# A change to a kernel

A Trainium2 kernel in raw Bass. Each change is traced through the code before it is run; then its result is given, and at the end why.

## The inputs

From the reference program:

~~~python
kernel_name = 'mk_macaron_d1_jaxref_r2_974712'
_drawn_inputs = setup_inputs
def setup_inputs(seed: int=0):
    np.random.seed(seed)
    _w = jnp.asarray
    def _L0_attn_setup():
        import jax, jax.numpy as jnp
        import numpy as np
        B, S, DIM, H = (2, 1024, 512, 16)
        D = DIM // H
        def _xavier(key, shape):
            a = float(np.sqrt(6.0 / (shape[0] + shape[1])))
            return jax.random.uniform(key, shape, minval=-a, maxval=a, dtype=jnp.float32)
        def _split_heads(t):
            b, s, _ = t.shape
            return t.reshape(b, s, H, D).transpose(0, 2, 1, 3).reshape(b * H, s, D)
        key = jax.random.key(seed)
        ks = jax.random.split(key, 8)
        x = jax.random.normal(ks[0], (B, S, DIM), dtype=jnp.float32)
        Wq = _xavier(ks[1], (DIM, DIM))
        Wk = _xavier(ks[2], (DIM, DIM))
        Wv = _xavier(ks[3], (DIM, DIM))
        Wo = _xavier(ks[4], (DIM, DIM))
        bq = jax.random.normal(ks[5], (DIM,), dtype=jnp.float32) * 0.02
        bk = jax.random.normal(ks[6], (DIM,), dtype=jnp.float32) * 0.02
        bv = jax.random.normal(ks[7], (DIM,), dtype=jnp.float32) * 0.02
        bo = jnp.zeros((DIM,), dtype=jnp.float32)
        return {'x': x, 'Wq': Wq, 'bq': bq, 'Wk': Wk, 'bk': bk, 'Wv': Wv, 'bv': bv, 'Wo': Wo, 'bo': bo}
    _L0_attn_in = _L0_attn_setup()
    def _L0_ffn_setup():
        import jax, jax.numpy as jnp
        import numpy as np
        B, S, D, E, H, K = (64, 1024, 512, 32, 2048, 8)
        key = jax.random.key(seed)
        k0, k1, k2, k3 = jax.random.split(key, 4)
        x = jax.random.normal(k0, (B, S, D), jnp.float32)
        gate_w = jax.random.normal(k1, (E, D), jnp.float32) * (1.0 / np.sqrt(D))
        gate_b = jnp.zeros((E,), jnp.float32)
        w1 = jax.random.normal(k2, (E, D + 1, H), jnp.float32) * (1.0 / np.sqrt(D + 1))
        w2 = jax.random.normal(k3, (E, H + 1, D), jnp.float32) * (1.0 / np.sqrt(H + 1))
        return {'x': x, 'gate_w': gate_w, 'gate_b': gate_b, 'w1': w1, 'w2': w2}
    _L0_ffn_in = _L0_ffn_setup()
    _d = {'L0_attn_x': _L0_attn_in['x'], 'L0_attn_Wq': _L0_attn_in['Wq'], 'L0_attn_bq': _L0_attn_in['bq'], 'L0_attn_Wk': _L0_attn_in['Wk'], 'L0_attn_bk': _L0_attn_in['bk'], 'L0_attn_Wv': _L0_attn_in['Wv'], 'L0_attn_bv': _L0_attn_in['bv'], 'L0_attn_Wo': _L0_attn_in['Wo'], 'L0_attn_bo': _L0_attn_in['bo'], 'L0_ffn_gate_w': _L0_ffn_in['gate_w'], 'L0_ffn_gate_b': _L0_ffn_in['gate_b'], 'L0_ffn_w1': _L0_ffn_in['w1'], 'L0_ffn_w2': _L0_ffn_in['w2']}
    _x0 = _d['L0_attn_x']
    _d['L0_attn_x'] = jax.random.normal(jax.random.fold_in(jax.random.key(seed), 1), (8, 1024, 512), dtype=_x0.dtype)
    del _x0
    return _d
def setup_inputs(seed=0):
    import zlib
    import numpy as np
    out = dict(_drawn_inputs(seed))
    spreads = {'L0_attn_bo': (0.0, 0.1), 'L0_ffn_gate_b': (0.0, 2.0)}
    factors = {'L0_attn_bq': 64.0, 'L0_attn_bk': 64.0, 'L0_attn_bv': 2.881}
    for name, (base, spread) in spreads.items():
        noise = np.random.default_rng([zlib.crc32(name.encode()), seed]).standard_normal(out[name].shape)
        drawn = base * np.exp(spread * noise) if base else spread * noise
        out[name] = jnp.asarray(drawn.astype(out[name].dtype))
    for name, factor in factors.items():
        out[name] = (out[name] * factor).astype(out[name].dtype)
    return out
~~~

## The kernel

This version passes the check below. Parts that the changes do not touch are left out, as marked.

~~~python
import concourse.bass as bass
from concourse import mybir
from contextlib import ExitStack
class Engine:
    def __init__(self, eng):
        self.eng, self.met = eng, {}
    def wait_ge(self, sem, value):
        if value > self.met.get(id(sem), 0):
            self.eng.wait_ge(sem, value)
            self.met[id(sem)] = value
    def dma_start(self, out, in_):
        return self.eng.dma_start(out, in_)
def macaron_block(nc, x, Wq, bq, Wk, bk, Wv, bv, Wo, bo, gate_w, gate_b, w1, w2, out):
    F = mybir.dt.float32
# ... lines 15 to 18 left out
    B, S, D, E, H = 8, 1024, 512, 32, 2048
    NT = B * S // 128
    LOWEST = -3.4028234663852886e38
# ... lines 22 to 32 stand in the diff
        SIZE = 57040
        CUT = 38272
        big = ctx.enter_context(nc.sbuf_tensor("big", [128, CUT], F))
        big2 = ctx.enter_context(nc.sbuf_tensor("big2", [128, SIZE - CUT], F))
        base = nc.sbuf_base - 4 * SIZE
        ps = ctx.enter_context(nc.psum_tensor("ps", [128, 8, 512], F))
        def sem(name):
            return ctx.enter_context(nc.semaphore(name))
# ... lines 41 to 47 left out
        SLOT = 4096
        w_at = 4 * SLOT
        xg_at = w_at + 3 * SLOT
        a = Area(xg_at + SLOT)
        m_at = a.at
        M = [a.take(2048).rearrange("p (h t) -> p h t", h=2) for _ in range(2)]
# ... lines 54 to 56 left out
        O = a.take(1024).rearrange("p (g n) -> p g n", g=2)
# ... lines 58 to 60 left out
        tri_at = a.at
# ... lines 62 to 68 stand in the diff
        os_at = a.at
        OS = [a.take(512) for _ in range(8)]
        hid_at = a.at
# ... lines 72 to 75 left out
        xs_at = a.at
        a.take(2048)
        oc_at = a.at
        a.take(2048)
        MT = a.take(256).rearrange("p (c e) -> p c e", c=8)
        assert a.at <= SIZE
        def at(p, n):
            t = Area(p)
            return t.take(n)
# ... lines 85 to 94 left out
        KH, KL, ATH, ATL = (halves(f"s{i}", wo_at + 512 * i, 512) for i in range(4))
# ... lines 96 to 104 left out
        X1 = [s.take(512) for _ in range(4)]
        PB = [s.take(1536).rearrange("p (u n) -> p u n", u=3) for _ in range(2)]
        X2, AT = s.take(512), s.take(512)
# ... lines 108 to 111 left out
        L = [at(xs_at, 1024), s.take(1024)]
        assert s.at == 4 * SLOT
        n3 = Area(hid_at)
        NX = 13
        XN3 = [n3.take(512) for _ in range(NX)]
# ... lines 117 to 125 left out
        XT4 = [at(p, 2048).rearrange("p (k t) -> p k t", k=4) for p in (wo_at, hid_at, ht_at)]
# ... lines 127 to 135 stand in the diff
        RS = [SM[:, 52 + i:53 + i] for i in range(4)]
        NHALF = SM[:, 56:57]
        GB = SM[:, 57:58]
        HALF = SM[:, 58:59]
        T8 = SM[:, 64:72]
        NMX = SM[:, 72:73]
        SUM = SM[:, 73:74]
        NM = [SM[:, 76 + i:77 + i] for i in range(2)]
        RSUM = SM[:, 74:75]
        DEN = SM[:, 80:96]
        RDEN = SM[:, 96:112]
        MVG = [SM[:, 112 + 8 * i:120 + 8 * i].rearrange("p (t m) -> p t m", m=2) for i in range(2)]
# ... lines 148 to 196 stand in the diff
            before[g] = max((h for h in range(g) if slot_of(h) == slot_of(g)), default=None)
# ... lines 198 to 216 left out
        def mm(o, l, r, start, stop):
            return nc.tensor.matmul(o, l, r, start=start, stop=stop, skip_group_check=True)
# ... lines 219 to 222 left out
        def tt(o, p, q, op):
            return nc.vector.tensor_tensor(o, p, q, op)
# ... lines 225 to 237 left out
        def select_pool(pool):
            pool.wait_ge(s_ht0, 4)
            nc.gpsimd.memset(SEL, 0.0).then_inc(s_selc, 1)
            for q in range(4):
                for v in range(4):
                    pool.wait_ge(s_selc, 1 + 4 * q + v)
                    nc.gpsimd.affine_select(out=SEL[:, 0:284], in_=SEL[:, 0:284], compare_op=ALU.not_equal, fill=1.0,
                                            base=28 + v - 1024 * q - 256 * v, pattern=[[-1, 284]],
                                            channel_multiplier=32).then_inc(s_selc, 1)
        def hidden_pool(pool, p):
# ... lines 248 to 251 left out
            else:
                pool.wait_ge(s_mtok, 16)
            for v in range(4):
# ... lines 255 to 261 stand in the diff
            act.wait_ge(s_cst, 7)
            nc.scalar.copy(UPTO, TRI).then_inc(s_tri, 1)
            nc.scalar.activation(AFTER, TRI, ACT.Identity, scale=-1.0, bias=1.0).then_inc(s_tri, 1)
        def topk_max(dve, e):
            R_ = quad(e % 8)
            if e < 8:
# ... lines 268 to 287 stand in the diff
            W = M[m][R_, b // 4, :]
            dve.wait_ge(s_exp, e + 1)
            nc.vector.reciprocal(RSUM[R_, :], SUM[R_, :]).then_inc(s_rsum, 1)
# ... lines 291 to 293 left out
        def merge_transpose_pe(pe, e, k):
# ... lines 295 to 297 left out
            for c in range(8):
                t = nc.tensor.transpose(ps[:, k, 32 * c:32 * c + 32],
                                        M[m][q:q + 32, b // 4, 128 * c:128 * c + 128], IDN[q:q + 32, q:q + 32])
            t.then_inc(s_mtr, 1)
# ... lines 302 to 309 stand in the diff
            pe.wait_ge(s_mt, e + 1)
# ... lines 311 to 325 left out
        def merge_end_dve(dve, e, k):
# ... lines 327 to 329 left out
            nc.vector.tensor_reduce(
                MG[:, :, 0:256].rearrange("p k (e b) -> p k e b", b=8)[:, :, :, e % 8],
                ps[:, k, :].rearrange("p (k q e) -> p k e q", k=4, q=4), AX.X, ALU.add).then_inc(s_mg, 1)
# ... lines 333 to 339 stand in the diff
                load_x(g)
# ... lines 341 to 390 left out
        def gate_act(act):
            act.wait_ge(s_gwT, 1)
            nc.scalar.copy(GT, ps[:, 0, 0:128].rearrange("p (k e) -> p k e", k=4)).then_inc(s_gt, 1)
            for g in range(-2, NG + 5):
                for j in range(4):
# ... lines 396 to 402 left out
                    if 0 <= g + 1 < NG:
                        h = g + 1
                        act.wait_ge(s_nm4, h + 1)
                        nc.scalar.activation(XLA[h % NX4][:, j, :], XLA[h % NX4][:, j, :], ACT.Identity,
                                             bias=NMG[h % 2][:, j:j + 1],
                                             scale=RSG[h % 2][:, j:j + 1]).then_inc(s_norm, 1)
                if 0 <= g - 1 < NG:
                    h = g - 1
# ... lines 411 to 417 stand in the diff
                for b in batch(g, 4):
# ... lines 419 to 469 left out
        def load_chunk(sp, g):
            e, part = (g // 4) % E, g % 4
            slot = slot_of(g)
            if part < 2:
                src = w1[e, 0:512, :].rearrange("(p k) n -> p k n", k=4)[:, 2 * part:2 * part + 2, :]
                dst = ring[slot].rearrange("p (k n) -> p k n", k=2)
            else:
                src = w2[e, 0:2048, :].rearrange("(j c i) n -> c j (i n)", j=4, i=4)[:, 2 * part - 4:2 * part - 2, :]
                dst = ring[slot].rearrange("p (j n) -> p j n", j=2)
            if before[g] is not None:
                sp.wait_ge(s_used, before[g] + 1)
            sp.dma_start(dst, src).then_inc(d_ring[slot], 16)
# ... lines 482 to 501 left out
        def load_xg(sp, h):
            sp.wait_ge(s_mtok, 4)
# ... lines 504 to 512 stand in the diff
                load_weight(sp, 1)
                load_xg(sp, 0)
                load_xg(sp, 1)
                load_weight(sp, 2)
# ... lines 517 to 527 stand in the diff
            for e in range(E):
                x, g = E * p + e, 4 * (E * p + e)
# ... lines 530 to 558 left out
                for j in range(4):
# ... lines 560 to 565 left out
                    if j % 2 == 1:
# ... lines 567 to 574 stand in the diff
            if p == 0:
# ... lines 576 to 604 left out
        def experts_dve(dve, p):
            dve.wait_ge(s_ht0, 4 * p + 4)
            for e in range(E):
# ... lines 608 to 615 left out
                if p == 0 and e == 0:
                    weights_dve(dve)
# ... lines 618 to 629 stand in the diff
            dve.wait_ge(d_b2, 64 * p + 64)
            for h in range(2):
                tt(O[:, h, :], ps[:, 6 + h, :], B2, ALU.add).then_inc(s_o, 1)
        def weights_pe(pe):
            for m in range(4):
                pe.wait_ge(d_wst[m % 2], 16 * (m // 2 + 1))
                for kt in range(4):
# ... lines 637 to 639 left out
                    for o in range(4):
                        t = nc.tensor.transpose(ps[:, 2 + u % 2, 128 * o:128 * o + 128],
# ... lines 642 to 648 stand in the diff
        def weights_act(act):
# ... lines 650 to 704 left out
        def ahead_dve(dve, t):
# ... lines 706 to 710 left out
            nc.vector.tensor_scalar(PST[t % 2][:, 2, :], ps[:, 2 + q % 2, :], STD[:, t:t + 1], None,
                                    ALU.mult).then_inc(s_ped, 1)
# ... lines 713 to 724 stand in the diff
                dve.wait_ge(s_och, h + 1)
                tt(OCL[h], ps[:, 4 + h, :].rearrange("p (k t) -> p k t", k=4), OCH[h].bitcast(F),
# ... lines 727 to 733 stand in the diff
            for h in range(2):
                act.wait_ge(s_ocT, h + 1)
                nc.scalar.copy(OCH[h], ps[:, 4 + h, :].rearrange("p (k t) -> p k t", k=4)).then_inc(s_och, 1)
# ... lines 737 to 758 left out
        def attention_sp(sp):
# ... lines 760 to 781 left out
            for n in range(-2, NT + 2):
                if 4 <= n + 3 < NT:
                    sp.wait_ge(s_x2, n)
# ... lines 785 to 794 stand in the diff
                m = n + 2
                if 0 <= m < NT and m % 8 == 7 and m // 8 + 2 < B:
                    sp.wait_ge(s_c, m + 1)
                    load_m(m // 8 + 2)
                if n == 1:
                    sp.wait_ge(s_ow, 6)
                    for g in range(4 * E, 4 * E + 3):
                        load_chunk(sp, g)
# ... lines 803 to 825 stand in the diff
                outer_pe(pe, v)
            pe.wait_ge(s_tri, 2)
            pe.wait_ge(s_wol, 1)
            for n in range(-2, NT + 9):
                live = 0 <= n < NT
                nxt = 0 <= n + 1 < NT
# ... lines 832 to 845 left out
                if live and c < 7:
# ... lines 847 to 852 left out
                    for g in range(4):
                        for r in range(4):
                            at_ = 128 * g + 32 * r
                            t = mm(ps[32 * r:32 * r + 32, 3, 32 * g:32 * g + 32], PB[i][:, 1, at_:at_ + 32],
                                   PB[i][:, 2, at_:at_ + 32], True, True)
                    t.then_inc(s_kv, 1)
# ... lines 859 to 865 stand in the diff
                            R_ = slice(32 * r, 32 * r + 32)
                            t = mm(ps[:, 4 + r, 128 * g:128 * g + 128], h4(KT)[R_, g, :], h4(QT)[R_, g, :], True, True)
# ... lines 868 to 885 left out
                if 0 <= n - 2 < NT:
# ... lines 887 to 889 left out
                    pe.wait_ge(s_L3, logged(n - 2))
                    transpose4(1, XN3[(n - 2) % NX]).then_inc(s_g3T, 1)
                m = n + 2
# ... lines 893 to 898 stand in the diff
                    for u in range(4):
                        t = mm(ps[:, 4 + u, :], MS[b % 2][32 * u:32 * u + 32, 128 * (m % 8):128 * (m % 8) + 128],
# ... lines 901 to 940 left out
        def attention_act(act):
            center_act(act)
            act.wait_ge(s_xsl, NT)
# ... lines 944 to 954 stand in the diff
                    nc.scalar.copy(KT, ps[:, 0, :]).then_inc(s_kt, 1)
                    act.wait_ge(s_qtT, n + 1)
# ... lines 957 to 978 stand in the diff
                    nc.scalar.copy(XT3[(n - 2) % 4], ps[:, 1, :].rearrange("p (k t) -> p k t", k=4)).then_inc(s_xt3, 1)
                if live:
                    act.wait_ge(s_av, n + 1)
                    act.wait_ge(s_atl, n)
                    nc.scalar.copy(AT, ps[:, 3, :]).then_inc(s_at, 1)
# ... lines 984 to 996 stand in the diff
                    act.wait_ge(s_lg3, m // 4 + 1)
                    act.wait_ge(s_wt, 8 + m // 8 - 3)
# ... lines 999 to 1006 left out
        def attention_dve(dve):
# ... lines 1008 to 1021 stand in the diff
                c = n % 8
                gb, done = divmod(n - 10, 8)
                m = n + 1
                if nxt:
# ... lines 1026 to 1036 stand in the diff
                    if c:
                        dve.wait_ge(s_kva, kvs(n))
# ... lines 1039 to 1049 stand in the diff
                        dve.wait_ge(s_S, 4 * n + r + 1)
                        tt(h4(ST[:, r, :]), h4(ps[:, 4 + r, :]), TRI.unsqueeze(1).broadcast_to([128, 4, 128]),
                           ALU.mult).then_inc(s_st, 1)
                if 0 <= n - 1 < NT:
                    m = n - 1
                    dve.wait_ge(s_op, m + 1)
# ... lines 1056 to 1082 stand in the diff
                    topk_mask(dve, 8 + gb)
                if n >= 10 and done == 1:
                    topk_weights(dve, 8 + gb)
                if n >= 10 and done == 4:
# ... lines 1087 to 1196 stand in the diff
            sp = Engine(eng)
            gate_sp(sp)
# ... lines 1199 to 1204 stand in the diff
            consts_pool(pool)
            gate_pool(pool)
            keybias_pool(pool)
            hidden_pool(pool, 0)
# ... lines 1209 to 1217 stand in the diff
            consts_act(act)
# ... lines 1219 to 1255 left out
~~~

## The check

Each version is built for the chip and then run in the instruction-level simulator with its race detector on. The run must end, and the outputs must be finite and agree with the reference within bounds. A version can fail by a data race, a semaphore race, a deadlock, NaN or inf, wrong values, a read of memory that it has not written, or a refusal by the build. The simulator fills memory that was never written with NaN and refuses most reads of bytes that still belong to an earlier tile.

## Change 1, to the kernel above

~~~diff
--- before.py
+++ after.py
@@ -22,11 +22,9 @@
     EPS = 1e-5
     xtd = nc.dram_tensor("xt_scratch", (B * S // 512, 128, 4, 512), F).ap()
     pd = nc.dram_tensor("p_scratch", (NT, 128, 3, D), F).ap()
-    XW = D + E
-    xmd = nc.dram_tensor("x2_weight_scratch", (B * S, XW), F).ap()
+    x2d = nc.dram_tensor("x2_scratch", (B, S, D), F).ap()
     xs = x.rearrange("b (c p) d -> (b c) p d", p=128)
-    x2s = xmd.rearrange("(n p) d -> n p d", p=128)
-    outr = out.rearrange("b s d -> (b s) d")
+    x2s = x2d.rearrange("b (c p) d -> (b c) p d", p=128)
     outs = out.rearrange("b (c p) d -> (b c) p d", p=128)
     ctx = ExitStack()
     with ctx:
@@ -62,7 +60,6 @@
         a.take(256)
         GT = a.take(128).rearrange("p (k e) -> p k e", k=4)
         BK, BO = a.take(512), a.take(512)
-        sm_at = a.at
         SM = a.take(384)
         wo_at = a.at
         WO = a.take(2048).rearrange("p (k n) -> p k n", k=4)
@@ -127,9 +124,9 @@
         XLA = [at(p, 2048).rearrange("p (t d) -> p t d", t=4) for p in (*range(w_at, m_at, 2048), os_at, os_at + 2048)]
         NX4 = len(XLA)
         TILES = [[XLA[n // 4][:, n % 4, :] for n in range(4 * NX4)], XN3]
-        XS = [at(wo_at + XW * i, XW) for i in range(11)] + [at(xs_at + XW * i, XW) for i in range(5)]
-        PICK, RANK = M[0][:, 0, :], M[0][:, 1, :]
-        WT = [BK[:, 32 * i:32 * i + 32] for i in range(16)]
+        FX = [at(p, 2048).rearrange("p (r n) -> p r n", r=4)
+              for p in (*range(0, w_at, 2048), os_at, os_at + 2048, wo_at, m_at, xs_at, oc_at, w_at, w_at + 2048)]
+        assert len(FX) == NT // 4
         ST6 = [SM[:, 8 * i:8 * i + 6] for i in range(4)]
         MV = [SM[:, 32 + 4 * i:34 + 4 * i] for i in range(4)]
         VE = [SM[:, 48 + i:49 + i] for i in range(4)]
@@ -148,49 +145,48 @@
         VEG, RSG, NMG = ([SM[:, p + 4 * i:p + 4 + 4 * i] for i in range(2)] for p in (128, 136, 144))
         STD = SM[:, 160:224]
         BVT = SM[:, 224:228]
-        ROW0 = [SM[:, 232 + h:233 + h] for h in range(2)]
-        NONE = SM[:, 240:248]
-        EARLIER = SM[:, 256:384]
-        IDX = nc.alloc_sbuf_tensor_at("idx", [128, 16], mybir.dt.uint32, offset=base + 4 * (sm_at + 160))[:, :]
+        SX2 = [SM[:, 228 + i:229 + i] for i in range(2)]
+        SQ2 = [SM[:, 230 + i:231 + i] for i in range(2)]
+        SX1 = [SM[:, 6 + 8 * i:7 + 8 * i] for i in range(2)]
+        SQ1 = [SM[:, 22 + 8 * i:23 + 8 * i] for i in range(2)]
         NG = NT // 4
         def sem(name):
             return ctx.enter_context(nc.semaphore(name))
         def sems(name, n):
             return [sem(f"{name}{i}") for i in range(n)]
-        d_gw, d_bias, d_b1, d_b2 = (sem(n) for n in ("d_gw", "d_bias", "d_b1", "d_b2"))
+        d_gw, d_gb, d_bias, d_b1, d_b2 = (sem(n) for n in ("d_gw", "d_gb", "d_bias", "d_b1", "d_b2"))
         d_xg, d_ring, d_wst = sems("d_xg", NX4), sems("d_ring", 8), sems("d_wst", 2)
         d_xts, d_xgl, d_pst = sems("d_xts", 3), sems("d_xgl", 2), sems("d_pst", 2)
         d_os, d_ms, d_pb = sems("d_os", 2), sems("d_ms", 2), sems("d_pb", 4)
         d_x1, d_x2 = sems("d_x1", 4), sems("d_x2", 2)
-        d_mt, d_pick, d_fs = sem("d_mt"), sems("d_pick", 2), sem("d_fs")
-        s_rank, s_cnt, s_own, s_twt = (sem(n) for n in ("s_rank", "s_cnt", "s_own", "s_twt"))
+        d_fl, d_fs = sems("d_fl", 3), sem("d_fs")
         s_cst, s_selc, s_tri, s_gwT, s_gt, s_bk, s_ht0 = (sem(n) for n in (
             "s_cst", "s_selc", "s_tri", "s_gwT", "s_gt", "s_bk", "s_ht0"))
         s_bst4, s_bag4, s_ve4, s_std, s_rs4, s_nm4, s_norm, s_tp4, s_xt4a, s_xt4d, s_lg4, s_L4 = (sem(n) for n in (
             "s_bst4", "s_bag4", "s_ve4", "s_std", "s_rs4", "s_nm4", "s_norm", "s_tp4", "s_xt4a", "s_xt4d", "s_lg4",
             "s_L4"))
-        s_top, s_exp, s_rsum, s_wt, s_mtr, s_mt, s_mtok, s_pr3, s_mend, s_mg = (
-            sem(n) for n in ("s_top", "s_exp", "s_rsum", "s_wt", "s_mtr", "s_mt", "s_mtok",
+        s_max, s_rep, s_nmx, s_ne, s_exp, s_rsum, s_wt, s_mtr, s_mt, s_mtok, s_pr3, s_mend, s_mg = (
+            sem(n) for n in ("s_max", "s_rep", "s_nmx", "s_ne", "s_exp", "s_rsum", "s_wt", "s_mtr", "s_mt", "s_mtok",
                              "s_pr3", "s_mend", "s_mg"))
         s_used, s_hg, s_htT, s_ht, s_pt, s_sel, s_o = (sem(n) for n in (
             "s_used", "s_hg", "s_htT", "s_ht", "s_pt", "s_sel", "s_o"))
         s_wT, s_wth, s_wtl, s_bo, s_bo2, s_xsh, s_xsl, s_pu, s_pea, s_ped = (sem(n) for n in (
             "s_wT", "s_wth", "s_wtl", "s_bo", "s_bo2", "s_xsh", "s_xsl", "s_pu", "s_pea", "s_ped"))
-        s_oc, s_ocT, s_och, s_ocl, s_ow, s_os = (sem(n) for n in (
-            "s_oc", "s_ocT", "s_och", "s_ocl", "s_ow", "s_os"))
-        s_c, s_x1, s_tk, s_tq, s_tv, s_x1st, s_x1ag, s_x1ve, s_x1rs, s_x1b = (sem(n) for n in (
-            "s_c", "s_x1", "s_tk", "s_tq", "s_tv", "s_x1st", "s_x1ag", "s_x1ve", "s_x1rs", "s_x1b"))
-        s_kb, s_qe, s_ke, s_v, s_ktT, s_kt, s_qtT, s_qt, s_S, s_st, s_av, s_at = (sem(n) for n in (
-            "s_kb", "s_qe", "s_ke", "s_v", "s_ktT", "s_kt", "s_qtT", "s_qt", "s_S", "s_st", "s_av", "s_at"))
+        s_ost, s_oag, s_oc, s_ocT, s_och, s_ocl, s_ow, s_os = (sem(n) for n in (
+            "s_ost", "s_oag", "s_oc", "s_ocT", "s_och", "s_ocl", "s_ow", "s_os"))
+        s_c, s_x1, s_tk, s_tq, s_tv, s_x1sq, s_x1ve, s_x1rs, s_x1b = (sem(n) for n in (
+            "s_c", "s_x1", "s_tk", "s_tq", "s_tv", "s_x1sq", "s_x1ve", "s_x1rs", "s_x1b"))
+        s_eb, s_qb, s_qe, s_ke, s_v, s_ktT, s_kt, s_qtT, s_qt, s_S, s_st, s_av, s_at = (sem(n) for n in (
+            "s_eb", "s_qb", "s_qe", "s_ke", "s_v", "s_ktT", "s_kt", "s_qtT", "s_qt", "s_S", "s_st", "s_av", "s_at"))
         s_kh, s_kl, s_after, s_ath, s_atl, s_woh, s_wol = (sem(n) for n in (
             "s_kh", "s_kl", "s_after", "s_ath", "s_atl", "s_woh", "s_wol"))
         s_upto, s_pr, s_red, s_rcp, s_qn, s_kv, s_kva, s_nm = (sem(n) for n in (
             "s_upto", "s_pr", "s_red", "s_rcp", "s_qn", "s_kv", "s_kva", "s_nm"))
-        s_op, s_x2, s_x2st, s_x2ag, s_x2ve, s_x2rs, s_x2n, s_g3T, s_xt3, s_lg3, s_L3, s_fin, s_fout = (
-            sem(n) for n in ("s_op", "s_x2", "s_x2st", "s_x2ag", "s_x2ve", "s_x2rs", "s_x2n", "s_g3T", "s_xt3", "s_lg3",
+        s_op, s_x2, s_x2sq, s_x2ve, s_x2rs, s_x2n, s_g3T, s_xt3, s_lg3, s_L3, s_fin, s_fout = (
+            sem(n) for n in ("s_op", "s_x2", "s_x2sq", "s_x2ve", "s_x2rs", "s_x2n", "s_g3T", "s_xt3", "s_lg3",
                              "s_L3", "s_fin", "s_fout"))
         def slot_of(g):
-            return g % 4 if g < 4 * E else (4, 5, 6, 7, 2, 0, 1, 3)[g % 8]
+            return g % 4 if g < 4 * E else 4 + g % 4
         turn, turns = {}, [0] * 8
         before = {}
         for g in range(8 * E):
@@ -255,7 +251,7 @@
                 pool.wait_ge(s_ht0, 4 * p + v)
                 nc.gpsimd.memset(HT[v], 0.0).then_inc(s_ht0, 1)
         def keybias_pool(pool):
-            pool.wait_ge(d_bias, 16 * 11)
+            pool.wait_ge(d_bias, 16 * 7)
             pool.wait_ge(s_rs4, NG)
             nc.gpsimd.tensor_tensor(BK, BK, BQ, ALU.add).then_inc(s_bk, 1)
         def consts_act(act):
@@ -268,20 +264,21 @@
                 dve.wait_ge(s_L4, 2 * e + 2)
             else:
                 dve.wait_ge(s_L3, 8 * (e - 8) + 8)
-            nc.vector.max(T8[R_, :], L[e // 8][R_, :]).then_inc(s_top, 1)
+            nc.vector.max(T8[R_, :], L[e // 8][R_, :]).then_inc(s_max, 1)
         def topk_replace(dve, e):
             R_, b, m = quad(e % 8), e % 8, e // 8
-            dve.wait_ge(s_top, 4 * e + 1)
-            nc.vector.match_replace(M[m][R_, b // 4, :], T8[R_, :], L[e // 8][R_, :], LOWEST).then_inc(s_top, 1)
-            nc.vector.tensor_scalar(NMX[R_, :], T8[R_, 0:1], -1.0, None, ALU.mult).then_inc(s_top, 1)
+            dve.wait_ge(s_max, e + 1)
+            nc.vector.match_replace(M[m][R_, b // 4, :], T8[R_, :], L[e // 8][R_, :], LOWEST).then_inc(s_rep, 1)
+            nc.vector.tensor_scalar(NMX[R_, :], T8[R_, 0:1], -1.0, None, ALU.mult).then_inc(s_nmx, 1)
         def topk_mask(dve, e):
             R_, b, m = quad(e % 8), e % 8, e // 8
             W = M[m][R_, b // 4, :]
-            dve.wait_ge(s_top, 4 * e + 2)
-            tt(W, L[e // 8][R_, :], W, ALU.not_equal).then_inc(s_top, 1)
+            dve.wait_ge(s_rep, e + 1)
+            tt(W, L[e // 8][R_, :], W, ALU.not_equal).then_inc(s_ne, 1)
         def topk_exp(act, e):
             R_ = quad(e % 8)
-            act.wait_ge(s_top, 4 * e + 4)
+            act.wait_ge(s_nmx, e + 1)
+            act.wait_ge(s_ne, e + 1)
             nc.scalar.activation(L[e // 8][R_, :], L[e // 8][R_, :], ACT.Exp, bias=NMX[R_, :], accum_out=SUM[R_, :]).then_inc(s_exp, 1)
         def topk_weights(dve, e):
             R_, b, m = quad(e % 8), e % 8, e // 8
@@ -302,8 +299,6 @@
         def merge_transpose_act(act, e, k):
             act.wait_ge(s_mtr, e + 1)
             act.wait_ge(s_mtok, e)
-            if e > 8:
-                act.wait_ge(d_mt, 16 * (e - 8))
             nc.scalar.copy(MT, ps[:, k, 0:256].rearrange("p (c e) -> p c e", c=8)).then_inc(s_mt, 1)
         def merge_tokens_pe(pe, e, k):
             b, m = e % 8, e // 8
@@ -333,7 +328,7 @@
         def gate_sp(sp):
             sp.dma_start(GW, gate_w).then_inc(d_gw, 16)
             for r in range(4):
-                sp.dma_start(GB[32 * r:32 * r + 32, :], gate_b.rearrange("(e a) -> e a", a=1)).then_inc(d_bias, 16)
+                sp.dma_start(GB[32 * r:32 * r + 32, :], gate_b.rearrange("(e a) -> e a", a=1)).then_inc(d_gb, 16)
             def load_x(g):
                 sp.dma_start(XLA[g % NX4], xs[4 * g:4 * g + 4].rearrange("t p d -> p t d")).then_inc(d_xg[g % NX4], 16)
             for g in range(NX4):
@@ -411,7 +406,7 @@
                     b, i = h // 2, h % 2
                     q = 32 * (b % 4)
                     act.wait_ge(s_lg4, h + 1)
-                    act.wait_ge(d_bias, 16 * 11)
+                    act.wait_ge(d_gb, 64)
                     act.wait_ge(s_wt, b - 3)
                     nc.scalar.activation(L[0][q:q + 32, 512 * i:512 * i + 512], ps[q:q + 32, 4, :], ACT.Identity,
                                          bias=GB[q:q + 32, :]).then_inc(s_L4, 1)
@@ -504,9 +499,10 @@
             sp.wait_ge(s_xsl, 4 * h - 4)
             sp.wait_ge(d_xts[h % 3], 16 * (h // 3 + 1))
             sp.dma_start(XG[h % 2], xtd[h]).then_inc(d_xgl[h % 2], 16)
-        def store_mt(sp, b):
-            sp.wait_ge(s_mt, 8 + b + 1)
-            sp.dma_start(xmd[S * b:S * b + S, D:XW].rearrange("(c p) e -> p c e", p=128), MT).then_inc(d_mt, 16)
+        def load_fx(sp, i):
+            h, c = i // 8, i % 8
+            src = x2s[32 * h:32 * h + 32].rearrange("(r c) p d -> c p r d", r=4)[c]
+            sp.dma_start(FX[i], src).then_inc(d_fl[(i >= 8) + (i >= 14)], 16)
         def experts_sp(sp, p):
             if p == 0:
                 load_weight(sp, 0)
@@ -517,11 +513,16 @@
                 load_weight(sp, 3)
             for e in range(E):
                 for g in range(4 * E * p + 4 * e, 4 * E * p + 4 * e + 4):
-                    ahead = 8 if p else 4
-                    if (g + ahead) // (4 * E) == p:
-                        load_chunk(sp, g + ahead)
+                    if (g + 4) // (4 * E) == p:
+                        load_chunk(sp, g + 4)
                 if p == 0 and e % 2 == 1 and 2 <= e // 2 + 1 < NT // 4:
                     load_xg(sp, e // 2 + 1)
+                if p == 1 and 8 <= e < 20 and e % 2 == 0:
+                    load_fx(sp, 8 + (e - 8) // 2)
+            if p == 1:
+                for i in (14, 15):
+                    sp.wait_ge(s_used, 8 * E - 3)
+                    load_fx(sp, i)
         def experts_pe(pe, p):
             pe.wait_ge(d_b1, 64 * p + 64)
             pe.wait_ge(s_mg, 8 * p + 8)
@@ -567,8 +568,6 @@
                         t.then_inc(s_used, 1)
                 if p == 0 and e == 0:
                     weights_pe(pe)
-                if p == 1 and 1 <= e < 3:
-                    rank_pe(pe, e - 1)
             if p == 0:
                 ahead_pe(pe, NT - 2)
             scatter_pe(pe, p, 7)
@@ -618,12 +617,6 @@
                     split_dve(dve, 0)
                 if p == 0 and e:
                     ahead_dve(dve, 2 * e - 1)
-                if p == 1 and 1 <= e < 3:
-                    rank_dve(dve, e - 1)
-                if p == 1 and e < 2:
-                    pick_dve(dve, e)
-                if p == 1 and e >= 16:
-                    weight_dve(dve, e - 16)
             if p == 0:
                 ahead_dve(dve, NT - 2)
             dve.wait_ge(s_sel, 8 * p + 8)
@@ -642,7 +635,7 @@
                                                 WST[m % 2][:, o, 128 * kt:128 * kt + 128], IDN[:, :])
                     t.then_inc(s_wT, 1)
             pe.wait_ge(s_wth, 16)
-            pe.wait_ge(d_bias, 16 * 11)
+            pe.wait_ge(d_bias, 16 * 7)
             for g in range(4):
                 t = mm(ps[:, 2, :], BVT[:, g:g + 1].broadcast_to([128, 128]), WO[:, g, :], g == 0, g == 3)
             t.then_inc(s_bo, 1)
@@ -713,12 +706,12 @@
         def center_dve(dve):
             for h in range(2):
                 dve.wait_ge(s_o, h + 1)
-                nc.vector.bn_stats(ST6[h], O[:, h, :]).then_inc(s_oc, 1)
+                nc.vector.bn_stats(ST6[h], O[:, h, :]).then_inc(s_ost, 1)
             for h in range(2):
-                dve.wait_ge(s_oc, h + 1)
-                nc.vector.bn_aggr(MV[h], ST6[h]).then_inc(s_oc, 1)
+                dve.wait_ge(s_ost, h + 1)
+                nc.vector.bn_aggr(MV[h], ST6[h]).then_inc(s_oag, 1)
             for h in range(2):
-                dve.wait_ge(s_oc, h + 3)
+                dve.wait_ge(s_oag, h + 1)
                 nc.vector.tensor_scalar(OC[h], O[:, h, :], MV[h][:, 0:1], 0.5, ALU.subtract, ALU.mult).then_inc(s_oc, 1)
             ahead_dve(dve, NT - 1)
             for h in range(2):
@@ -727,7 +720,7 @@
                    ALU.subtract).then_inc(s_ocl, 1)
         def center_pe(pe):
             for h in range(2):
-                pe.wait_ge(s_oc, h + 5)
+                pe.wait_ge(s_oc, h + 1)
                 pe.wait_ge(s_pt, 8)
                 transpose4(4 + h, OC[h]).then_inc(s_ocT, 1)
         def center_act(act):
@@ -785,10 +778,7 @@
                     load_x1(n + 3)
                 if 0 <= n - 1 < NT:
                     sp.wait_ge(s_x2, n)
-                    sp.dma_start(x2s[n - 1][:, 0:D], X2).then_inc(d_x2[(n - 1) % 2], 16)
-                    sp.dma_start(outs[n - 1], X2).then_inc(d_x2[(n - 1) % 2], 16)
-                if n >= 13 and (n - 13) % 8 == 0 and n < NT:
-                    store_mt(sp, (n - 13) // 8)
+                    sp.dma_start(x2s[n - 1], X2).then_inc(d_x2[(n - 1) % 2], 16)
                 if 0 <= n and n + 4 < NT:
                     sp.wait_ge(s_av, n + 1)
                     load_p(n + 4)
@@ -803,23 +793,23 @@
                 if n == NT:
                     sp.wait_ge(s_pr, NT)
                     load_b1(sp)
-            sp.wait_ge(s_av, NT)
-            sp.wait_ge(s_op, NT)
-            load_chunk(sp, 4 * E + 3)
-            load_chunk(sp, 4 * E + 4)
-            sp.wait_ge(s_x2, NT)
-            load_chunk(sp, 4 * E + 5)
-            sp.wait_ge(s_x2n, NT)
-            sp.wait_ge(d_x2[0], 32 * (NT // 2))
-            sp.wait_ge(d_x2[1], 32 * (NT // 2))
-            load_chunk(sp, 4 * E + 6)
-            sp.wait_ge(s_lg3, NT // 4)
-            sp.wait_ge(s_wt, 16)
-            load_chunk(sp, 4 * E + 7)
-            store_mt(sp, 7)
+                    sp.wait_ge(s_av, NT)
+                    sp.wait_ge(d_x2[0], 16 * 16)
+                    sp.wait_ge(d_x2[1], 16 * 16)
+                    load_fx(sp, 0)
+                    load_fx(sp, 4)
+                if n == NT + 1:
+                    sp.wait_ge(s_op, NT)
+                    load_chunk(sp, 4 * E + 3)
+                    sp.wait_ge(s_x2n, NT)
+                    sp.wait_ge(d_x2[1], 16 * (NT // 2))
+                    for i in (1, 2, 3, 5, 6):
+                        load_fx(sp, i)
             sp.wait_ge(s_mg, 16)
             load_b2(sp)
-            sp.wait_ge(d_mt, 16 * B)
+            load_fx(sp, 7)
+            sp.wait_ge(d_x2[0], 16 * (NT // 2))
+            sp.wait_ge(d_x2[1], 16 * (NT // 2))
         def attention_pe(pe):
             center_pe(pe)
             for v in range(5):
@@ -859,7 +849,7 @@
                 if live:
                     pe.wait_ge(s_kt, n + 1)
                     pe.wait_ge(s_qt, n + 1)
-                    for s_ in (s_x1, s_tk, s_tq, s_tv):
+                    for s_ in (s_x1sq, s_tk, s_tq, s_tv):
                         pe.wait_ge(s_, min(n + 2, NT))
                     for g in range(4):
                         for r in range(4):
@@ -893,6 +883,8 @@
                 if m < NT:
                     if live:
                         pe.wait_ge(s_st, 4 * n + 4)
+                    for s_ in (s_x1sq, s_tk, s_tq, s_tv):
+                        pe.wait_ge(s_, n + 2)
                     b = m // 8
                     pe.wait_ge(d_ms[b % 2], 64 * (b // 2 + 1))
                     pe.wait_ge(d_os[b // 4], 16 * 16)
@@ -944,11 +936,17 @@
             nc.scalar.copy(WOH, WO).then_inc(s_woh, 1)
             for v in range(6):
                 outer_act(act, v)
+            act.wait_ge(s_bk, 1)
+            nc.scalar.activation(BK, BK, ACT.Exp).then_inc(s_eb, 1)
             for n in range(-2, NT + 9):
                 live = 0 <= n < NT
                 nxt = 0 <= n + 1 < NT
                 m = n + 1
                 gb, done = divmod(n - 10, 8)
+                if nxt:
+                    act.wait_ge(s_x1, m + 1)
+                    nc.scalar.activation(ps[:, 7, :], X1[m % 4], ACT.Square, bias=SX1[m % 2], scale=-float(D),
+                                         accum_out=SQ1[m % 2]).then_inc(s_x1sq, 1)
                 if live:
                     act.wait_ge(s_ktT, n + 1)
                     act.wait_ge(s_S, 4 * n)
@@ -957,22 +955,35 @@
                     act.wait_ge(s_av, n)
                     nc.scalar.copy(QT, ps[:, 1, :]).then_inc(s_qt, 1)
                 if nxt:
-                    act.wait_ge(s_tq, m + 1)
+                    act.wait_ge(s_tk, m + 1)
                     act.wait_ge(s_x1rs, m + 1)
-                    nc.scalar.activation(PB[m % 4][:, 0, :], PB[m % 4][:, 0, :], ACT.Exp,
-                                         scale=RS[m % 2]).then_inc(s_qe, 1)
-                    act.wait_ge(s_kb, m + 1)
-                    nc.scalar.activation(PB[m % 4][:, 1, :], PB[m % 4][:, 1, :], ACT.Exp).then_inc(s_ke, 1)
+                    nc.scalar.activation(PB[m % 4][:, 1, :], PB[m % 4][:, 1, :], ACT.Exp,
+                                         scale=RS[m % 2]).then_inc(s_ke, 1)
                     act.wait_ge(s_ke, m + 1)
                     act.wait_ge(s_wol, 1)
                     act.wait_ge(s_upto, m)
                     act.wait_ge(s_after, kvs(m))
                     nc.scalar.copy(KH, PB[m % 4][:, 1, :]).then_inc(s_kh, 1)
+                    act.wait_ge(s_tq, m + 1)
+                    nc.scalar.activation(PB[m % 4][:, 0, :], PB[m % 4][:, 0, :], ACT.Exp,
+                                         scale=RS[m % 2]).then_inc(s_qe, 1)
                     act.wait_ge(s_tv, m + 1)
                     nc.scalar.activation(PB[m % 4][:, 2, :], PB[m % 4][:, 2, :], ACT.Identity,
                                          scale=RS[m % 2]).then_inc(s_v, 1)
+                if 0 <= n - 2 < NT:
+                    t = n - 2
+                    act.wait_ge(s_nm, t + 1)
+                    nc.scalar.activation(XN3[t % NX], X2, ACT.Identity, bias=NM[t % 2],
+                                         scale=RS[2 + t % 2]).then_inc(s_x2n, 1)
                 if n >= 10 and done == 1:
                     topk_exp(act, 8 + gb)
+                if 0 <= n - 1 < NT:
+                    t = n - 1
+                    act.wait_ge(s_x2, t + 1)
+                    if t >= NX:
+                        act.wait_ge(s_mtok, 8 + (t - NX) // 8 + 1)
+                    nc.scalar.activation(XN3[t % NX], X2, ACT.Square, bias=SX2[t % 2], scale=-float(D),
+                                         accum_out=SQ2[t % 2]).then_inc(s_x2sq, 1)
                 if 0 <= n - 2 < NT:
                     act.wait_ge(s_g3T, n - 1)
                     act.wait_ge(s_lg3, (n - 2) // 4)
@@ -984,13 +995,6 @@
                     act.wait_ge(s_at, n + 1)
                     act.wait_ge(s_op, n)
                     nc.scalar.copy(ATH, AT).then_inc(s_ath, 1)
-                if 0 <= n - 1 < NT:
-                    m = n - 1
-                    act.wait_ge(s_nm, m + 1)
-                    if m >= NX:
-                        act.wait_ge(s_mtok, 8 + (m - NX) // 8 + 1)
-                    nc.scalar.activation(XN3[m % NX], X2, ACT.Identity, bias=NM[m % 2],
-                                         scale=RS[2 + m % 2]).then_inc(s_x2n, 1)
                 if 0 <= n - 2 < NT and (n - 2) % 4 == 3:
                     m = n - 2
                     q = 32 * (m // 8 % 4)
@@ -1008,14 +1012,6 @@
             center_dve(dve)
             dve.wait_ge(s_woh, 1)
             tt(WOL, WO, WOH.bitcast(F), ALU.subtract).then_inc(s_wol, 1)
-            dve.wait_ge(s_bk, 1)
-            def stats(i, src, s_src, s_st_, s_ag, s_ve, n):
-                dve.wait_ge(s_src, n + 1)
-                nc.vector.bn_stats(ST6[i], src).then_inc(s_st_, 1)
-                dve.wait_ge(s_st_, n + 1)
-                nc.vector.bn_aggr(MV[i], ST6[i]).then_inc(s_ag, 1)
-                dve.wait_ge(s_ag, n + 1)
-                nc.vector.tensor_scalar(VE[i], MV[i][:, 1:2], EPS, None, ALU.add).then_inc(s_ve, 1)
             for n in range(-2, NT + 9):
                 live = 0 <= n < NT
                 nxt = 0 <= n + 1 < NT
@@ -1026,11 +1022,11 @@
                     dve.wait_ge(s_c, m + 1)
                     dve.wait_ge(d_x1[m % 4], 16 * (m // 4 + 1))
                     nc.vector.scalar_tensor_tensor(out=X1[m % 4], in0=ps[:, 7, :], scalar=0.5, in1=X1[m % 4],
-                                                   op0=ALU.mult, op1=ALU.add).then_inc(s_x1, 1)
+                                                   op0=ALU.mult, op1=ALU.add,
+                                                   accum_out=SX1[m % 2]).then_inc(s_x1, 1)
                     dve.wait_ge(d_pb[m % 4], 16 * (m // 4 + 1))
                     for u, s_ in ((1, s_tk), (0, s_tq), (2, s_tv)):
                         tt(PB[m % 4][:, u, :], ps[:, 4 + u, :], PB[m % 4][:, u, :], ALU.add).then_inc(s_, 1)
-                    stats(m % 2, X1[m % 4], s_x1, s_x1st, s_x1ag, s_x1ve, m)
                 if live and c < 7:
                     dve.wait_ge(s_kv, kvs(n) + 1)
                     dve.wait_ge(s_av, n)
@@ -1039,11 +1035,6 @@
                         tt(KV[(c + 1) % 2], ps[:, 3, 0:128], KV[c % 2], ALU.add).then_inc(s_kva, 1)
                     else:
                         nc.vector.tensor_copy(KV[1], ps[:, 3, 0:128]).then_inc(s_kva, 1)
-                if nxt:
-                    dve.wait_ge(s_x1rs, m + 1)
-                    dve.wait_ge(s_tk, m + 1)
-                    nc.vector.scalar_tensor_tensor(out=PB[m % 4][:, 1, :], in0=PB[m % 4][:, 1, :], scalar=RS[m % 2],
-                                                   in1=BK, op0=ALU.mult, op1=ALU.add).then_inc(s_kb, 1)
                 if live:
                     dve.wait_ge(s_av, n)
                     for r in range(4):
@@ -1056,27 +1047,19 @@
                     dve.wait_ge(s_x1b, m + 1)
                     if m:
                         dve.wait_ge(s_x2n, m)
-                        dve.wait_ge(d_x2[(m - 1) % 2], 32 * ((m - 1) // 2 + 1))
-                    tt(X2, ps[:, 0, :], X1[m % 4], ALU.add).then_inc(s_x2, 1)
-                    stats(2 + m % 2, X2, s_x2, s_x2st, s_x2ag, s_x2ve, m)
+                        dve.wait_ge(d_x2[(m - 1) % 2], 16 * ((m - 1) // 2 + 1))
+                    nc.vector.scalar_tensor_tensor(out=X2, in0=ps[:, 0, :], scalar=1.0, in1=X1[m % 4], op0=ALU.mult,
+                                                   op1=ALU.add, accum_out=SX2[m % 2]).then_inc(s_x2, 1)
                 if nxt:
                     j = (n + 1) % 4
-                    Q3 = PB[j][:, 0, :].rearrange("p (h d) -> p h d", h=16)
                     dve.wait_ge(s_upto, n + 2)
-                    dve.wait_ge(s_qe, n + 2)
+                    dve.wait_ge(s_qb, n + 2)
                     tt(PR, ps[:, 2, :], PB[j][:, 0, :], ALU.mult).then_inc(s_pr, 1)
                     dve.wait_ge(s_pr, n + 2)
                     nc.vector.tensor_reduce(DEN, PR.rearrange("p (h d) -> p h d", h=16), AX.X, ALU.add).then_inc(s_red, 1)
                     dve.wait_ge(s_red, n + 2)
+                    dve.wait_ge(s_qn, n + 1)
                     nc.vector.reciprocal(RDEN, DEN).then_inc(s_rcp, 1)
-                    dve.wait_ge(s_rcp, n + 2)
-                    tt(Q3, Q3, RDEN.unsqueeze(2).broadcast_to([128, 16, 32]), ALU.mult).then_inc(s_qn, 1)
-                if 0 <= n - 1 < NT:
-                    m = n - 1
-                    dve.wait_ge(s_x2rs, m + 1)
-                    dve.wait_ge(s_x2n, m - 1)
-                    nc.vector.tensor_scalar(NM[m % 2], MV[2 + m % 2][:, 0:1], RS[2 + m % 2], -1.0, ALU.mult,
-                                            ALU.mult).then_inc(s_nm, 1)
                 if n >= 10 and done == 0:
                     topk_max(dve, 8 + gb)
                     topk_replace(dve, 8 + gb)
@@ -1087,110 +1070,71 @@
                     merge_end_dve(dve, 8 + gb, 3)
         def attention_pool(pool):
             pool.wait_ge(s_bo2, 1)
+            pool.wait_ge(s_eb, 1)
             for n in range(-2, NT + 2):
                 m = n + 1
                 if 0 <= m < NT:
+                    j = m % 4
+                    Q3 = PB[j][:, 0, :].rearrange("p (h d) -> p h d", h=16)
+                    pool.wait_ge(s_x1sq, m + 1)
+                    pool.wait_ge(s_atl, n)
+                    nc.gpsimd.tensor_scalar(VE[m % 2], SQ1[m % 2], 1.0 / D ** 3, EPS, ALU.mult,
+                                            ALU.add).then_inc(s_x1ve, 1)
                     pool.wait_ge(s_x1ve, m + 1)
-                    pool.wait_ge(s_x2rs, n - 2)
-                    pool.wait_ge(s_atl, n)
-                    for s_ in (s_kb, s_qe, s_v):
+                    for s_ in (s_ke, s_qe, s_v):
                         pool.wait_ge(s_, m - 1)
                     nc.gpsimd.tensor_tensor(RS[m % 2], VE[m % 2], NHALF, ALU.pow).then_inc(s_x1rs, 1)
                     pool.wait_ge(s_kh, m + 1)
                     pool.wait_ge(s_x1rs, m + 1)
-                    nc.gpsimd.tensor_tensor(KL, PB[m % 4][:, 1, :], KH.bitcast(F), ALU.subtract).then_inc(s_kl, 1)
-                    pool.wait_ge(s_x1st, m + 1)
+                    nc.gpsimd.tensor_tensor(KL, PB[j][:, 1, :], KH.bitcast(F), ALU.subtract).then_inc(s_kl, 1)
+                    pool.wait_ge(s_qe, m + 1)
                     pool.wait_ge(s_kl, m + 1)
-                    nc.gpsimd.tensor_tensor(X1[m % 4], X1[m % 4], BO, ALU.add).then_inc(s_x1b, 1)
+                    nc.gpsimd.tensor_tensor(PB[j][:, 0, :], PB[j][:, 0, :], BK, ALU.mult).then_inc(s_qb, 1)
+                    pool.wait_ge(s_qb, m + 1)
+                    nc.gpsimd.tensor_tensor(X1[j], X1[j], BO, ALU.add).then_inc(s_x1b, 1)
+                    pool.wait_ge(s_rcp, m + 1)
+                    pool.wait_ge(s_x1b, m + 1)
+                    nc.gpsimd.tensor_tensor(Q3, Q3, RDEN.unsqueeze(2).broadcast_to([128, 16, 32]),
+                                            ALU.mult).then_inc(s_qn, 1)
                 m = n - 1
                 if 0 <= m < NT:
+                    pool.wait_ge(s_x2sq, m + 1)
+                    pool.wait_ge(s_x2n, m - 1)
+                    pool.wait_ge(s_qn, min(n + 2, NT))
+                    nc.gpsimd.tensor_scalar(VE[2 + m % 2], SQ2[m % 2], 1.0 / D ** 3, EPS, ALU.mult,
+                                            ALU.add).then_inc(s_x2ve, 1)
                     pool.wait_ge(s_x2ve, m + 1)
-                    pool.wait_ge(s_x1b, min(n + 2, NT))
                     nc.gpsimd.tensor_tensor(RS[2 + m % 2], VE[2 + m % 2], NHALF, ALU.pow).then_inc(s_x2rs, 1)
+                    pool.wait_ge(s_x2rs, m + 1)
+                    nc.gpsimd.tensor_scalar(NM[m % 2], SX2[m % 2], RS[2 + m % 2], -1.0 / D, ALU.mult,
+                                            ALU.mult).then_inc(s_nm, 1)
                 if 0 <= n < NT:
                     pool.wait_ge(s_ath, n + 1)
-                    pool.wait_ge(s_x2rs, n)
+                    pool.wait_ge(s_nm, n)
                     nc.gpsimd.tensor_tensor(ATL, AT, ATH.bitcast(F), ALU.subtract).then_inc(s_atl, 1)
-        def rank_pool(pool):
-            pool.wait_ge(s_c, NT)
-            nc.gpsimd.iota(RANK, [[1, S]], base=1, channel_multiplier=0,
-                           allow_small_or_imprecise_dtypes=True).then_inc(s_rank, 1)
-            pool.wait_ge(s_rank, 1)
-            nc.gpsimd.memset(EARLIER, 1.0).then_inc(s_rank, 1)
-            pool.wait_ge(s_rank, 2)
-            nc.gpsimd.affine_select(out=EARLIER, in_=EARLIER, compare_op=ALU.is_ge, fill=0.0, base=-1,
-                                    pattern=[[1, 128]], channel_multiplier=-1).then_inc(s_rank, 1)
-            for q in range(3):
-                pool.wait_ge(s_rank, 3 + q)
-                nc.gpsimd.memset(EARLIER[32 * q:32 * q + 32, 32 * q + 32:128], 0.0).then_inc(s_rank, 1)
-            for h in range(2):
-                for q in range(4):
-                    pool.wait_ge(s_rank, 6 + 4 * h + q)
-                    nc.gpsimd.memset(ROW0[h][32 * q:32 * q + 32, :], float(S * (4 * h + q) - 1)).then_inc(s_rank, 1)
-        def pick_dve(dve, h):
-            dve.wait_ge(s_c, NT)
-            if h:
-                dve.wait_ge(s_own, 4)
-            nc.vector.tensor_scalar(PICK, M[1][:, h, :], 0.0, None, ALU.not_equal).then_inc(s_own, 1)
-        def rank_pe(pe, h):
-            pe.wait_ge(s_rank, 14)
-            pe.wait_ge(s_own, 7 * h + 1)
-            for i in range(2):
-                t = mm(ps[:, 2 + i, :], EARLIER, PICK[:, 512 * i:512 * i + 512], True, True)
-            t.then_inc(s_cnt, 1)
-        def rank_dve(dve, h):
-            n = 7 * h
-            dve.wait_ge(s_cnt, h + 1)
-            for i in range(2):
-                P_ = PICK[:, 512 * i:512 * i + 512]
-                nc.vector.scalar_tensor_tensor(out=P_, in0=ps[:, 2 + i, :], scalar=0.0, in1=P_, op0=ALU.is_equal,
-                                               op1=ALU.mult).then_inc(s_own, 1)
-            dve.wait_ge(s_own, n + 3)
-            tt(PICK, PICK, RANK, ALU.mult).then_inc(s_own, 1)
-            dve.wait_ge(s_own, n + 4)
-            nc.vector.max(T8, PICK).then_inc(s_own, 1)
-            dve.wait_ge(s_own, n + 5)
-            nc.vector.tensor_scalar(NONE, T8, 0.0, float(4 * B * S), ALU.is_equal, ALU.mult).then_inc(s_own, 1)
-            dve.wait_ge(s_own, n + 6)
-            nc.vector.scalar_tensor_tensor(out=IDX[:, 8 * h:8 * h + 8], in0=T8, scalar=ROW0[h], in1=NONE, op0=ALU.add,
-                                           op1=ALU.add).then_inc(s_own, 1)
-        def gather_pool(pool):
-            pool.wait_ge(d_mt, 16 * B)
-            for i in range(2):
-                pool.wait_ge(d_x2[i], 32 * (NT // 2))
-            pool.wait_ge(s_op, NT)
-            for i in range(16):
-                pool.wait_ge(s_own, 7 * (i // 8) + 7)
-                nc.gpsimd.indirect_dma_start(
-                    out=XS[i], out_offset=None, in_=xmd,
-                    in_offset=bass.IndirectOffsetOnAxis(ap=IDX[:, i:i + 1], axis=0),
-                    bounds_check=B * S - 1, oob_is_err=False).then_inc(d_pick[i // 8], 16)
-        def weight_dve(dve, i):
-            dve.wait_ge(d_pick[i // 8], 16 * 8)
-            nc.vector.transpose(WT[i], XS[i][:, D:XW]).then_inc(s_twt, 1)
+        def final_sp(sp):
+            for i in range(NT // 4):
+                h, c = i // 8, i % 8
+                dst = outs[32 * h:32 * h + 32].rearrange("(r c) p d -> c p r d", r=4)[c]
+                sp.wait_ge(s_fout, 4 * i + 4)
+                sp.dma_start(dst, FX[i]).then_inc(d_fs, 16)
+            sp.wait_ge(d_fs, 16 * (NT // 4))
         def final_pe(pe):
-            pe.wait_ge(s_twt, 16)
-            for i in range(16):
-                h = i // 8
-                pe.wait_ge(s_o, 3 + h)
-                pe.wait_ge(s_fout, i - 3)
-                for q in range(4):
-                    R_ = slice(32 * q, 32 * q + 32)
-                    t = mm(ps[R_, i % 4, :], WT[i][R_, :], O[R_, h, :], True, True)
+            pe.wait_ge(s_o, 4)
+            for i in range(NT // 4):
+                h, c = i // 8, i % 8
+                pe.wait_ge(s_fout, 4 * i - 4)
+                for r in range(4):
+                    R_ = slice(32 * r, 32 * r + 32)
+                    t = mm(ps[:, 4 * (i % 2) + r, :], M[1][R_, h, 128 * c:128 * c + 128], O[R_, h, :], True, True)
                 t.then_inc(s_fin, 1)
         def final_dve(dve):
-            for i in range(16):
+            for i in range(NT // 4):
                 dve.wait_ge(s_fin, i + 1)
-                nc.vector.scalar_tensor_tensor(out=XS[i][:, 0:D], in0=ps[:, i % 4, :], scalar=0.5,
-                                               in1=XS[i][:, 0:D], op0=ALU.mult, op1=ALU.add).then_inc(s_fout, 1)
-        def final_pool(pool):
-            for i in range(16):
-                pool.wait_ge(s_fout, i + 1)
-                nc.gpsimd.indirect_dma_start(
-                    out=outr, out_offset=bass.IndirectOffsetOnAxis(ap=IDX[:, i:i + 1], axis=0),
-                    in_=XS[i][:, 0:D], in_offset=None,
-                    bounds_check=B * S - 1, oob_is_err=False).then_inc(d_fs, 16)
-            pool.wait_ge(d_fs, 16 * 16)
+                dve.wait_ge(d_fl[(i >= 8) + (i >= 14)], 16 * (2 if i >= 14 else 6 if i >= 8 else 8))
+                for r in range(4):
+                    nc.vector.scalar_tensor_tensor(out=FX[i][:, r, :], in0=ps[:, 4 * (i % 2) + r, :], scalar=0.5,
+                                                   in1=FX[i][:, r, :], op0=ALU.mult, op1=ALU.add).then_inc(s_fout, 1)
         block = ctx.enter_context(nc.Block())
         @block.sync
         def _(eng):
@@ -1199,6 +1143,7 @@
             experts_sp(sp, 0)
             attention_sp(sp)
             experts_sp(sp, 1)
+            final_sp(sp)
         @block.gpsimd
         def _(eng):
             pool = Engine(eng)
@@ -1209,9 +1154,6 @@
             select_pool(pool)
             attention_pool(pool)
             hidden_pool(pool, 1)
-            rank_pool(pool)
-            gather_pool(pool)
-            final_pool(pool)
         @block.scalar
         def _(eng):
             act = Engine(eng)
~~~

### Trace

1. Hunks in order.
 - DRAM `xmd` becomes `x2d` (B,S,D), and `outr` goes.
 - `sm_at` goes. `XS`, `PICK`, `RANK`, `WT` become 16 `FX` tiles of 2048.
 - SM columns: `IDX`, `EARLIER` and others go; `SX1`, `SQ1`, `SX2`, `SQ2` are added.
 - Semaphores: `d_gb`, `d_fl` added, `s_top` and `s_oc` split, and attention names renewed. `slot_of` is now `4 + g % 4`.
 - `d_bias` waits drop to 16\*7. Top-k waits are split. `store_mt` becomes `load_fx`.
 - Experts: lookahead is 4; rank, pick and weight calls go.
 - Attention: mean and variance move from `bn_stats` to `accum_out` and a Square; the key bias becomes a factor on q; `s_qn` moves to the pool.
 - Final: dense matmul from `M[1]`, stores from SP.

2. Bias counts. Four GB loads move from `d_bias` to `d_gb`: 11-4=7, and `act.wait_ge(d_gb, 64)` is 4\*16. The count agrees with the old total.

3. SM columns. `ST6[i]` takes 8i..8i+5, so 6 and 14 (`SX1`) and 22 and 30 (`SQ1`) lie in gaps. `BVT` ends at 228; `SX2` is 228-229 and `SQ2` 230-231. No overlap is printed.

4. Ring. Chunks 128, 129, 130 take slots 4, 5, 6 at n=1; 131 takes 7 after `s_op` NT, as in the old slot map. For g=128 chunk 132 reuses slot 4 after `s_used` 129; the last chunk, 255, waits for 252. At g=252 nothing is loaded. Slots 0-3 are thus free for FX 0-7.

5. Statistics. The Square computes (SX-512x)², whose sum is D³·var, and `1.0 / D ** 3` restores var. `-1.0 / D` times SX times RS is -mean·rstd. Values agree.
 Bank 7 as Square scratch: DVE reads c there and signals `s_x1`; ACT then writes. Can PE write bank 7 first? S waits `s_x1sq` at min(n+2,NT), and the c matmul for m=n+2 waits n+2. At n=-1 that asks for tile 0, whose c came at n=-2. At n=30 both ask for tile 31. At n=63 S asks for 64. Bank 7 is ordered.

6. WAR on the small columns. `SX1[m%2]`: DVE writes after `s_c` m+1, which PE signals after `s_x1sq` m, so Square m-2 is done. `SQ1`: ACT already waited `s_x1rs` for tile m-1. `RS[m%2]`: pool waits `s_ke`, `s_qe`, `s_v` at m-1. `SX2` and `X2`: DVE waits `s_x2n` m, so tile m-1's Square, NM and normalise are done. `NM` and `RS[2+..]`: `s_x2n` m-1. `RDEN`: `s_qn` n+1. `X1 += BO` follows `s_x1sq`. All hold.

7. Key bias. exp(k·rs+b) = exp(k·rs)·exp(b), and the factor sits on q before both PR and the division, so numerator and denominator share it. `BK` is exponentiated after `s_bk`; pool reads it after `s_eb`. PR waits `s_qb`; `s_qn` writes Q only after `s_rcp`. With deviations of about 1.28 each for bq and bk, exp stays far from overflow.

8. Deadlock in the new loop. Middle trip n=20.
 - DVE: x1(21), KV, S(20), X2(19), PR(21).
 - X2(19) asks `s_x2n` 19, tile 18; ACT does that at n=20 before its Square of X2(19), from `s_nm` 19 given in pool trip 19.
 - Pool trip 20: RS(21), KL, q factor, qn(21), then NM(19) after `s_x2sq` 20, then ATL(20). ACT does Square(19) before AT(20).
 - ACT's kh(21) needs tile 20's upto and not X2(19). PE's transpose of XN3 tile 18 needs only ACT's earlier step.
 No cycle in the printed lines. At n=-2 only waits of 0 apply. At n=64 pool has m=63 in its second part, and at n=65 ACT normalises tile 63. XN3 slot reuse at t=13 waits `s_mtok` 9 in ACT trip 14, the same trip as before. Some PE lines are left out.

9. x2 through DRAM. FX(0) reads tiles 0, 8, 16, 24. At n=64 SP has seen `s_x2` 64, and DVE holds each X2 write for the previous store, so the first 32 stores are complete; the waits of 256 per semaphore fit. FX 8-15 read tiles 32-63 and are issued after both `d_x2` reach 512. The Trainium skill (DMA page) makes the full completion count the ordering, which these waits use.

10. FX destinations. FX 0-7 cover 0..16383, the attention scratch `s`. Old releases by slot: slot 2 after `s_av` and `s_op`; slot 0 after `s_x2`; slot 1 after `s_x2n` and `d_x2`; slot 3 after `s_lg3` and `s_wt` 16.
 Now FX0 and FX4 go after `s_av`; 1, 2, 3, 5, 6 after `s_op`, `s_x2n`, `d_x2`; FX7 after `s_mg` 16. `L[1]` is the last 1024, 15360..16383, inside FX7. Does FX6, 12288..14335, overlap something read by the last logits, such as `XT3`? Its definition is left out, and the old slot-3 wait on `s_lg3` leaves the question open. Where X1 lies relative to FX0 is likewise unseen.

11. Later FX. `wo_at`, `os_at` (4096) and `hid_at` are adjacent: 2048+4096=6144, and old XS took 5984 of it in this phase. `m_at` is `M[0]`, reused as PICK before; `M[1]` stays. FX12 and FX13 fill xs and oc exactly, up to MT. FX14 and FX15 are slot 4: `s_used` 253 means chunk 252 is consumed. FX8 is issued at e=8, long after attention.

12. Counts. `d_fl` groups hold 8, 6, 2 loads; the waits are 128, 96, 32, each a full group. For i=0 PE waits `s_fout` -4; i=2 waits 4; i=9 waits 32, which is i=7 done; i=15 waits 56, which is i=13. Each is the previous user of those four banks. SP stores i after 4i+4, and `d_fs` ends at 256.

13. Dense final. Row tile r reads `M[1]` rows 32r..32r+31 (batch 4h+r) and O of the same rows, each into its own bank, so that different row tiles do not access the same bank at the same time, which the Trainium skill's PSUM page rules out. Output is 128 tokens × 512 fp32, one bank. FX[:, r] holds tile 8·(4h+r)+c, matching `dst`. `M[1]` holds the weights that were transposed into MT, zero for unpicked tokens, so the dense sum equals the old one. `s_o` 4 frees banks 6 and 7, and follows the scatter that consumed the rest.

14. Split chains. `topk_exp` waits both `s_nmx` and `s_ne`; OC counts start at 1 again, and `center_pe` waits h+1. Removed `d_mt` and `s_own` have no printed reader left.

15. Weighing. No printed line yields a fault. The riskiest new access is FX6 and FX0 loaded into attention scratch; `sp.wait_ge(s_x2n, NT)` and `sp.wait_ge(s_av, NT)` guard them as far as shown, with the layout unseen. If that fails, a data race would come first. The forecast is a pass.

Verdict before the run: it passes the check (chance of passing: 77 in 100).

### Result

The version passed the check. It also gave the right result on a Trainium2 chip.

## Why change 1 passed

A near version failed with a data race:

~~~text
PsumBankConflict: PSUM bank conflict (core 0): PE WRITE(ps) and the earlier DVE READ(ps) both use PSUM bank 4, partitions 0-31, and nothing orders them: the earlier instruction is DVE instruction #427 and engine PE is only synchronized with DVE instructions through #426.
Prior Instruction I-7462 : DVE TensorTensor out=[dt.float32@big_set+4096:[[38272, 128], [1, 512]]] in=[dt.float32@ps_set+2048:[[4096, 128], [1, 512]], dt.float32@big_set+4096:[[38272, 128], [1, 512]]] op=AluOpType.add  update:S[s_tq]++1
[cut]
~~~

From that version to this one:

~~~diff
--- before.py
+++ after.py
@@ -884,4 +884,6 @@
                     if live:
                         pe.wait_ge(s_st, 4 * n + 4)
+                    for s_ in (s_x1sq, s_tk, s_tq, s_tv):
+                        pe.wait_ge(s_, n + 2)
                     b = m // 8
                     pe.wait_ge(d_ms[b % 2], 64 * (b // 2 + 1))
~~~

The reuse of PSUM banks 4 to 7 by the outer matmul `ps[:, 4 + u, :]` for tile m = n+2 could most easily have broken. DVE adds banks 5, 4, 6 into `PB` for the previous tile (`s_tk`, `s_tq`, `s_tv`), and the ACT Square writes bank 7 (`s_x1sq`). The S matmul's waits of `min(n + 2, NT)` cover live trips. At n=-1 there is no S matmul, yet tile 1 is written while tile 0 may still be read. The added `pe.wait_ge(s_, n + 2)` then demands 1 on all four.

The near version lacks only those two lines. Its message names a DVE add that reads bank 4 and updates `s_tq`, with PE synchronized only through the instruction before it, which fits the `s_tk` add. The PE write is likely the n=-1 outer matmul; the message does not identify it.

Before the change, ACT waited `s_tq` before `KH`, and `RS` depended on `stats`, queued after the `s_tv` add. PE's use of `KH` likely carried that order, though those PE lines are left out. Now, of the reads and writes of banks 4 to 7 for its tile, `KH` needs the `s_tk` add, the Square and what comes before these two, but not the `s_tq` and `s_tv` adds. The rule, that PE and DVE on one bank and quadrant must be ordered, stands in the PSUM page and the message.

The trace in hindsight. The forecast was right. Step 5 decided it: it quoted the new n+2 wait and reached n=-1, but applied it to bank 7 only; banks 4 to 6, among them bank 4, where the near version failed, were never closed. Step 8 is false in "At n=-2 only waits of 0 apply": the PE there also waits 64 on `d_ms` and `16 * 16` = 256 on `d_os`. Step 10 rested on left-out layout, and step 8 on partly left-out PE lines. The pass settles, for the simulator, the doubts about FX6 against the last logits and FX0 against `X1`; the correct chip result agrees.

To carry over. When a change reorders which results an engine's later signals depend on, recheck every PSUM bank that was ordered only through that chain, especially on prologue trips where a conditional block and its waits are skipped.
